# Earlier magnitude sums and weight refills for ring slots 0 and 1 at the start of the binary convolution layers

A Trainium2 kernel in raw Bass, reviewed for correctness before it was run.

## The reference

~~~python
import numpy as np
import jax
import jax.numpy as jnp
def _softmax(x, axis=-1):
    return jax.nn.softmax(x, axis=axis)
def _gelu(x):
    return jax.nn.gelu(x, approximate=True)
def _silu(x):
    return jax.nn.silu(x)
def _sigmoid(x):
    return jax.nn.sigmoid(x)
def _layernorm(x, axis=-1, eps=1e-05):
    m = jnp.mean(x, axis=axis, keepdims=True)
    v = jnp.var(x, axis=axis, keepdims=True)
    return (x - m) / jnp.sqrt(v + eps)
def _scatter_add(tgt, idx, src, axis=0):
    return tgt.at[idx].add(src)
def _segment_sum(src, seg, n):
    return jax.ops.segment_sum(src, seg, n)
kernel_name = 'mk_conv_preact_d4_conv_nhwc32_r2_df3bb2'
def setup_inputs(seed: int=0):
    np.random.seed(seed)
    _w = jnp.asarray
    def _rec_inputs():
        import jax
        import jax.numpy as jnp
        _gk = jax.random.key(seed)
        x = -0.0005207 + 1.001 * jax.random.normal(jax.random.fold_in(_gk, 1), (32, 32, 32, 32), jnp.float32)
        return x
    x = _rec_inputs()
    def _L0_conv_setup():
        import jax, jax.numpy as jnp
        import numpy as np
        EPS = 1e-05
        K = 3
        PAD = 1
        def binarize(x):
            scale = jnp.mean(jnp.abs(x))
            return jnp.sign(x) * scale
        key = jax.random.key(seed)
        k1, k2, k3 = jax.random.split(key, 3)
        B, Cin, Cout, H, W = (32, 32, 32, 32, 32)
        x = jax.random.normal(k1, (B, Cin, H, W), dtype=jnp.float32)
        weight = jax.random.normal(k2, (1, Cout, Cin, H, W, K * K), dtype=jnp.float32)
        bias_p = jax.random.normal(k3, (1, Cout, H, W), dtype=jnp.float32)
        gamma = jnp.ones((Cout,), dtype=jnp.float32)
        beta = jnp.zeros((Cout,), dtype=jnp.float32)
        return {'x': x, 'weight': weight, 'bias_p': bias_p, 'gamma': gamma, 'beta': beta}
    _L0_conv_all = _L0_conv_setup()
    _L0_conv_in = {k: v for k, v in _L0_conv_all.items() if k in ('weight', 'bias_p', 'gamma', 'beta')}
    del _L0_conv_all
    def _L1_conv_setup():
        import jax, jax.numpy as jnp
        import numpy as np
        KERNEL = 3
        PADDING = 1
        def _extract_patches(px, k):
            oh = px.shape[2] - k + 1
            ow = px.shape[3] - k + 1
            cols = [px[:, :, i:i + oh, j:j + ow] for i in range(k) for j in range(k)]
            p = jnp.stack(cols, axis=-1)
            return p.reshape(p.shape[:-1] + (k, k))
        key = jax.random.key(seed)
        k1, k2 = jax.random.split(key)
        x = jax.random.normal(k1, (32, 32, 32, 32), dtype=jnp.float32)
        weights = jax.random.uniform(k2, (32, 32, 32, 32, KERNEL, KERNEL), dtype=jnp.float32)
        return {'x': x, 'weights': weights}
    _L1_conv_all = _L1_conv_setup()
    _L1_conv_in = {k: v for k, v in _L1_conv_all.items() if k in ('weights',)}
    del _L1_conv_all
    def _L2_conv_setup():
        import jax, jax.numpy as jnp
        import numpy as np
        EPS = 1e-05
        K = 3
        PAD = 1
        def binarize(x):
            scale = jnp.mean(jnp.abs(x))
            return jnp.sign(x) * scale
        key = jax.random.key(seed)
        k1, k2, k3 = jax.random.split(key, 3)
        B, Cin, Cout, H, W = (32, 32, 32, 32, 32)
        x = jax.random.normal(k1, (B, Cin, H, W), dtype=jnp.float32)
        weight = jax.random.normal(k2, (1, Cout, Cin, H, W, K * K), dtype=jnp.float32)
        bias_p = jax.random.normal(k3, (1, Cout, H, W), dtype=jnp.float32)
        gamma = jnp.ones((Cout,), dtype=jnp.float32)
        beta = jnp.zeros((Cout,), dtype=jnp.float32)
        return {'x': x, 'weight': weight, 'bias_p': bias_p, 'gamma': gamma, 'beta': beta}
    _L2_conv_all = _L2_conv_setup()
    _L2_conv_in = {k: v for k, v in _L2_conv_all.items() if k in ('weight', 'bias_p', 'gamma', 'beta')}
    del _L2_conv_all
    def _L3_conv_setup():
        import jax, jax.numpy as jnp
        import numpy as np
        B, C, H = (32, 32, 32)
        def _pm_cross_pairs(ks):
            a, b = ([], [])
            for j in range(1, ks):
                for i in range(ks - j):
                    a.append(i)
                    b.append(i + j)
            return (np.array(a, dtype=np.int32), np.array(b, dtype=np.int32))
        key = jax.random.key(seed)
        k1, k2 = jax.random.split(key)
        ia, ib = _pm_cross_pairs(H)
        hk = ia.shape[0] + 2 * H
        x = jax.random.normal(k1, (B, C, H, H), dtype=jnp.float32)
        weight = 0.1 * jax.random.normal(k2, (C, H, hk, H), dtype=jnp.float32)
        return {'x': x, 'weight': weight, 'idx_a': jnp.asarray(ia), 'idx_b': jnp.asarray(ib)}
    _L3_conv_all = _L3_conv_setup()
    _L3_conv_in = {k: v for k, v in _L3_conv_all.items() if k in ('weight', 'idx_a', 'idx_b')}
    del _L3_conv_all
    return {'x': x, 'L0_conv_weight': _L0_conv_in['weight'], 'L0_conv_bias_p': _L0_conv_in['bias_p'], 'L0_conv_gamma': _L0_conv_in['gamma'], 'L0_conv_beta': _L0_conv_in['beta'], 'L1_conv_weights': _L1_conv_in['weights'], 'L2_conv_weight': _L2_conv_in['weight'], 'L2_conv_bias_p': _L2_conv_in['bias_p'], 'L2_conv_gamma': _L2_conv_in['gamma'], 'L2_conv_beta': _L2_conv_in['beta'], 'L3_conv_weight': _L3_conv_in['weight'], 'L3_conv_idx_a': _L3_conv_in['idx_a'], 'L3_conv_idx_b': _L3_conv_in['idx_b']}
def reference(x, L0_conv_weight, L0_conv_bias_p, L0_conv_gamma, L0_conv_beta, L1_conv_weights, L2_conv_weight, L2_conv_bias_p, L2_conv_gamma, L2_conv_beta, L3_conv_weight, L3_conv_idx_a, L3_conv_idx_b):
    import jax
    import jax.numpy as jnp
    def _L0_conv_ref(x, weight, bias_p, gamma, beta):
        import jax, jax.numpy as jnp
        import numpy as np
        EPS = 1e-05
        K = 3
        PAD = 1
        def binarize(x):
            scale = jnp.mean(jnp.abs(x))
            return jnp.sign(x) * scale
        B, C, H, W = x.shape
        xp = jnp.pad(x, ((0, 0), (0, 0), (PAD, PAD), (PAD, PAD)))
        patches = jnp.stack([xp[:, :, i:i + H, j:j + W] for i in range(K) for j in range(K)], axis=-1)
        wb = binarize(weight)[0]
        out = jnp.einsum('bchwk,ochwk->bohw', patches, wb)
        out = out + bias_p
        mean = out.mean(axis=(0, 2, 3), keepdims=True)
        var = out.var(axis=(0, 2, 3), keepdims=True)
        out = gamma[None, :, None, None] * (out - mean) * jax.lax.rsqrt(var + EPS) + beta[None, :, None, None]
        out = jax.nn.relu(out)
        return binarize(out)
    def _L1_conv_ref(x, weights):
        import jax, jax.numpy as jnp
        import numpy as np
        KERNEL = 3
        PADDING = 1
        def _extract_patches(px, k):
            oh = px.shape[2] - k + 1
            ow = px.shape[3] - k + 1
            cols = [px[:, :, i:i + oh, j:j + ow] for i in range(k) for j in range(k)]
            p = jnp.stack(cols, axis=-1)
            return p.reshape(p.shape[:-1] + (k, k))
        px = jnp.pad(x, ((0, 0), (0, 0), (PADDING, PADDING), (PADDING, PADDING)))
        patches = _extract_patches(px, KERNEL)
        out = jnp.einsum('bcwhij,hwocij->bohw', patches, weights)
        return out
    def _L2_conv_ref(x, weight, bias_p, gamma, beta):
        import jax, jax.numpy as jnp
        import numpy as np
        EPS = 1e-05
        K = 3
        PAD = 1
        def binarize(x):
            scale = jnp.mean(jnp.abs(x))
            return jnp.sign(x) * scale
        B, C, H, W = x.shape
        xp = jnp.pad(x, ((0, 0), (0, 0), (PAD, PAD), (PAD, PAD)))
        patches = jnp.stack([xp[:, :, i:i + H, j:j + W] for i in range(K) for j in range(K)], axis=-1)
        wb = binarize(weight)[0]
        out = jnp.einsum('bchwk,ochwk->bohw', patches, wb)
        out = out + bias_p
        mean = out.mean(axis=(0, 2, 3), keepdims=True)
        var = out.var(axis=(0, 2, 3), keepdims=True)
        out = gamma[None, :, None, None] * (out - mean) * jax.lax.rsqrt(var + EPS) + beta[None, :, None, None]
        out = jax.nn.relu(out)
        return binarize(out)
    def _L3_conv_ref(x, weight, idx_a, idx_b):
        import jax, jax.numpy as jnp
        import numpy as np
        B, C, H = (32, 32, 32)
        def _pm_cross_pairs(ks):
            a, b = ([], [])
            for j in range(1, ks):
                for i in range(ks - j):
                    a.append(i)
                    b.append(i + j)
            return (np.array(a, dtype=np.int32), np.array(b, dtype=np.int32))
        cross = x[..., idx_a] * x[..., idx_b]
        feat = jnp.concatenate([x, x * x, cross], axis=-1)
        return jnp.einsum('bcij,cijo->bcio', feat, weight)
    def _gn(v, G=16, eps=1e-05):
        B_, H_, W_, C_ = v.shape
        g = v.reshape(B_, H_, W_, G, C_ // G)
        m = jnp.mean(g, axis=(1, 2, 4), keepdims=True)
        s = jnp.var(g, axis=(1, 2, 4), keepdims=True)
        return ((g - m) / jnp.sqrt(s + eps)).reshape(v.shape)
    def _ln_c(v, eps=1e-06):
        m = jnp.mean(v, axis=-1, keepdims=True)
        s = jnp.var(v, axis=-1, keepdims=True)
        return (v - m) / jnp.sqrt(s + eps)
    def _ln_t(v, eps=1e-05):
        m = jnp.mean(v, axis=-1, keepdims=True)
        s = jnp.var(v, axis=-1, keepdims=True)
        return (v - m) / jnp.sqrt(s + eps)
    def _to_tokens(v):
        B_, H_, W_, C_ = v.shape
        return v.reshape(B_, H_ * W_, C_)
    def _from_tokens(t, like):
        return t.reshape(like.shape)
    x = x + _L0_conv_ref(_gn(x), L0_conv_weight, L0_conv_bias_p, L0_conv_gamma, L0_conv_beta)
    x = x + _L1_conv_ref(_gn(x), L1_conv_weights)
    x = x + _L2_conv_ref(_gn(x), L2_conv_weight, L2_conv_bias_p, L2_conv_gamma, L2_conv_beta)
    x = x + _L3_conv_ref(_gn(x), L3_conv_weight, L3_conv_idx_a, L3_conv_idx_b)
    return x
_drawn_inputs = setup_inputs
def setup_inputs(seed=0):
    import zlib
    import numpy as np
    out = dict(_drawn_inputs(seed))
    spreads = {'L0_conv_gamma': (1.0, 0.2),
     'L0_conv_beta': (0.0, 0.1),
     'L2_conv_gamma': (1.0, 0.6),
     'L2_conv_beta': (0.0, 2.0)}
    factors = {'L2_conv_bias_p': 25.5}
    for name, (base, spread) in spreads.items():
        noise = np.random.default_rng([zlib.crc32(name.encode()), seed]).standard_normal(out[name].shape)
        drawn = base * np.exp(spread * noise) if base else spread * noise
        out[name] = jnp.asarray(drawn.astype(out[name].dtype))
    for name, factor in factors.items():
        out[name] = (out[name] * factor).astype(out[name].dtype)
    return out
~~~

## The kernel before

This version passed the check below.

Parts that the change does not touch are left out, as marked.

~~~python
from contextlib import ExitStack
import concourse.bass as bass
from concourse import mybir
F32 = mybir.dt.float32
F16 = mybir.dt.float16
BF16 = mybir.dt.bfloat16
I32 = mybir.dt.int32
ALU = mybir.AluOpType
ACT = mybir.ActivationFunctionType
X = mybir.AxisListType.X
P = 128
B = C = H = W = 32
G = 4
V = 32 // G
U = 32
ROW = V * B
STATE = U * ROW
TAPS = 3
KC = TAPS * C
KS = 3 * W
CHUNK = V * G * TAPS * C
PAD = U + 2
UC = 2
RING = 4
ACT_ABS = 640
NCHUNK = 8
CU = U // NCHUNK
GN_COUNT = C * H * 2
BN_COUNT = B * H * W
GN_EPS = 1e-5
BN_EPS = 1e-5
HALF_SCALE = 1024.0
PAIRS = W * (W - 1) // 2
FEATS = 2 * W + PAIRS
PT = 4
FT = 1 + PT
FP = PAIRS // PT
ROWS = [2 * W] + PT * [FP]
COLS = [sum(ROWS[:t]) for t in range(FT)]
C4 = 4
NK = V * C // C4
PART = RING * C4 * B
NPART = NK // RING
POS = G * C4
FCOL = POS * B
W3CHUNK = FT * POS * W
CENTRE_AFTER, SCALE_AFTER, HIGH_AFTER, LOW_AFTER = 1, 2, 3, 4
SIGNS_AFTER = (5, 7)
WEIGHTS_AFTER = (2, 3, 6, 7)
ROWS_AFTER = 5
X_PIECES = 5
MASKS = 2
def build(nc, x, w_conv, bias, gamma_beta, w_own, w_pairs, mats, sel_rows, sel_index, own_affine, out):
    ctx = ExitStack()
    with ctx:
        def sb(name, shape, dt):
            return ctx.enter_context(nc.sbuf_tensor(name, shape, dt))
        def sem(name):
            return ctx.enter_context(nc.semaphore(name))
        def sems(name, n):
            return [sem(f"{name}{i}") for i in range(n)]
        state_a = sb("state_a", [P, STATE], F32)
        state_b = sb("state_b", [P, STATE], F32)
        work = sb("work", [P, 2 * STATE], F32)
        norm = work[:, 0:STATE]
        norm16 = norm.bitcast(F16)
        WIN = UC * PAD * B
        window = [work[0:KC, STATE + n * WIN:STATE + (n + 1) * WIN] for n in range(2)]
        SPARE = STATE + 2 * WIN
        zeros = work[0:C, SPARE:SPARE + PAD * B]
        sel_i = work[0:KS, SPARE + PAD * B:SPARE + PAD * B + 2 * FEATS].bitcast(I32).rearrange("p (s n) -> p s n", s=2)
        spare = work[0:1, 2 * STATE - 1:2 * STATE]
        SPARE += PAD * B + 2 * FEATS
        unused = work[0:KC, SPARE:SPARE + CHUNK // 2].bitcast(BF16)
        wring = sb("wring", [P, RING, CHUNK], F32)
        signs = sb("signs", [P, 2, CHUNK], F16)
        bias_sb = [sb(f"bias{m}", [P, U * V], F32) for m in range(2)]
        gb_sb = sb("gb_sb", [P, 4], F32)
        mats_sb = sb("mats_sb", [P, 4, P], F32)
        in_quadrant, everywhere, same_channel, same_pair = (mats_sb[:, n, :] for n in range(4))
        stats = sb("stats", [P, 6, 512], F32)
        red = stats[:, 0:2, :]
        mean, rstd, tmp_a, tmp_b = (stats[:, n, :] for n in range(2, 6))
        PAIR = ROW // 2
        narrow_rstd = rstd[:, ROW:ROW + PAIR]
        x_front = tmp_b[:, 0:ROW]
        u_sums = stats[:, 0:2, :].rearrange("p s n -> p (s n)")
        u_squares = stats[:, 2:4, :].rearrange("p s n -> p (s n)")
        u_squared = [tmp_a[:, 0:ROW], tmp_b[:, 0:ROW]]
        abs_sums = sb("abs_sums", [P, 2 * U], F32)
        row_sums = sb("row_sums", [P, U * V], F32)
        square_sums = sb("square_sums", [P, U], F32)
        abs_sum = sb("abs_sum", [P, 1], F32)
        sc = sb("sc", [P, 32], F32)
        relu_sums = sb("relu_sums", [P, NCHUNK], F32)
        sel = sb("sel", [KS, 2, FEATS], F16)
        row_id = sb("row_id", [KS, 1], F32)
        own = sb("own", [ROWS[0], 2], F32)
        parts = work[0:KS, :].bitcast(F16).rearrange("p (g n) -> p g n", g=G)
        feats = [state_b[0:FP, n * FT * FCOL:(n + 1) * FT * FCOL].rearrange("p (t n) -> p t n", t=FT) for n in range(2)]
        BESIDE = 2 * FT * FCOL
        xn = state_b[:, BESIDE:BESIDE + PART]
        hi_lo = signs[:, 0, 0:2 * PART].rearrange("p (k n) -> p k n", k=2)
        left = state_b[0:FP, BESIDE + PART:BESIDE + PART + 2 * FCOL].rearrange("p (s n) -> p s n", s=2)
        psum = ctx.enter_context(nc.psum_tensor("psum", [P, 8, 512], F32))
        image = nc.dram_tensor("image", (C, PAD, PAD, B), I32, kind="Internal").ap()
        parts_dram = nc.dram_tensor("parts_dram", (G, W, 2, NPART, PART), F16, kind="Internal").ap()
        x_in = sems("x_in", NCHUNK)
        consts_in = sem("consts_in")
        mats_in = sem("mats_in")
        zeros_set = sem("zeros_set")
        border_in = sem("border_in")
        sel_made = sem("sel_made")
        w_in = sems("w_in", RING)
        signs_made = sem("signs_made")
        abs_made = sem("abs_made")
        conv_done = sem("conv_done")
        bank_free = sem("bank_free")
        window_in = sems("window_in", 2)
        image_in = [sems(f"image_in{l}_", NCHUNK) for l in range(3)]
        squares = sems("squares", 4)
        gn_red = sems("gn_red", 4)
        gn_acc = sems("gn_acc", 4)
        gn_sums = sems("gn_sums", 4)
        xn_made = sems("xn_made", 4)
        hi_made = sems("hi_made", 3)
        norm_made = sems("norm_made", 3)
        state_done = sems("state_done", 4)
        abs_red = sems("abs_red", 2)
        abs_total = sems("abs_total", 2)
        rows_summed = sem("rows_summed")
        rows_squared = sem("rows_squared")
        u_row_squared = sem("u_row_squared")
        u_row_summed = sem("u_row_summed")
        tile_free = sems("tile_free", 2)
        bn_sums_in = sems("bn_sums_in", 2)
        bn_sums = sems("bn_sums", 2)
        bn_affine = sems("bn_affine", 2)
        relu_made = sems("relu_made", 2)
        masks_made = sems("masks_made", 2)
        masked = sems("masked", 2)
        relu_red = sems("relu_red", 2)
        relu_total = sems("relu_total", 2)
        inverse = sem("inverse")
        root = sem("root")
        dve_chain = sem("dve_chain")
        act_chain = sem("act_chain")
        transposed = sem("transposed")
        centred = sem("centred")
        hi_split = sem("hi_split")
        lo_split = sem("lo_split")
        parts_out = sem("parts_out")
        parts_in = sem("parts_in")
        first_part_in = sem("first_part_in")
        gathered = sem("gathered")
        left_made = sem("left_made")
        feats_made = sem("feats_made")
        mixed = sem("mixed")
        result_made = sem("result_made")
        out_sem = sem("out_sem")
        block = ctx.enter_context(nc.Block())
        states = [(state_a, state_b), (state_a, state_b), (state_b, state_a)]
        def rows(t, c):
            return t[:, c * CU * ROW:(c + 1) * CU * ROW]
        def one(j):
            return slice(j, j + 1) if isinstance(j, int) else bass.ds(j, 1)
        def load_part(queue, j, k, landed):
            queue.dma_start(parts[k * W:(k + 1) * W, :, bass.ds(j * PART, PART)],
                            parts_dram[:, :, min(k, 1), one(j), :].rearrange("g w o n -> w g (o n)")
                            ).then_inc(landed, 16)
        @block.sync
        def _(sp):
            def load_weights(layer, u, slot):
                if layer < 3:
                    sp.dma_start(wring[0:KC, slot, :], w_conv[layer][u]).then_inc(w_in[slot], 16)
                else:
                    sp.dma_start(wring[0:ROWS[0], slot, 0:POS * W], w_own[u]).then_inc(w_in[slot], 16)
                    sp.dma_start(wring[0:FP, slot, POS * W:W3CHUNK], w_pairs[u]).then_inc(w_in[slot], 16)
            def load_rows(n, u, taps=range(1, TAPS)):
                for tap in taps:
                    sp.dma_start(window[n][tap * C:(tap + 1) * C, :].bitcast(I32),
                                 image[:, bass.ds(u + tap, UC), :, :].rearrange("c u v b -> c (u v b)")
                                 ).then_inc(window_in[n], 16)
            for c in range(NCHUNK):
                sp.dma_start(rows(state_a, c), rows(x, c)).then_inc(x_in[c], 16)
            sp.dma_start(mats_sb[:, :, :], mats).then_inc(mats_in, 16)
            for s in range(RING):
                load_weights(0, s, s)
            sp.wait_ge(zeros_set, 1)
            zi = zeros.bitcast(I32)
            for edge in (0, PAD - 1):
                sp.dma_start(image[:, edge, :, :].rearrange("c v b -> c (v b)"), zi).then_inc(border_in, 16)
                sp.dma_start(image[:, 1:PAD - 1, edge, :],
                             zi[:, 0:U * B].rearrange("c (u b) -> c u b", u=U)).then_inc(border_in, 16)
            sp.wait_ge(border_in, 64)
            for layer in range(3):
                ni = norm.bitcast(I32).rearrange("p (u n) -> p u n", u=U)
                if layer:
                    for n in range(2):
                        sp.wait_ge(window_in[n], 16 * TAPS * 8 * layer)
                    sp.wait_ge(conv_done, U * layer)
                def slot_used(u):
                    if layer == 1:
                        sp.wait_ge(conv_done, U * layer + u + 1)
                    else:
                        sp.wait_ge(signs_made, U * (layer // 2) + u + 1)
                        sp.wait_ge(abs_made, U * (layer // 2) + u + 1)
                def next_weights(u, s):
                    slot_used(u)
                    load_weights(layer, u + RING, s)
                def next_rows(u, it, s):
                    sp.wait_ge(tile_free[s // 2], it + ((U // UC // 2 - 1) * layer + 1))
                    load_rows(s // 2, u + 1 + UC)
                for c in range(NCHUNK):
                    sp.wait_ge(norm_made[layer], c + 1)
                    for g in range(G):
                        sp.dma_start(image[:, 1 + c * CU:1 + (c + 1) * CU, 1 + g * V:1 + (g + 1) * V, :]
                                     .rearrange("c u v b -> c u (v b)"),
                                     ni[g * C:(g + 1) * C, c * CU:(c + 1) * CU, :]).then_inc(image_in[layer][c], 16)
                    if c < 2:
                        sp.wait_ge(image_in[layer][c], 16 * G)
                        load_rows(c, c * UC, range(c, TAPS))
                    if layer != 1 and c == ROWS_AFTER:
                        next_rows(1, 0, 1)
                    if layer != 1 and c in WEIGHTS_AFTER:
                        s = WEIGHTS_AFTER.index(c)
                        next_weights(s, s)
                for c in range(2, NCHUNK):
                    sp.wait_ge(image_in[layer][c], 16 * G)
                for s in range(RING):
                    if layer == 1:
                        next_weights(s, s)
                    if s == 3 or layer == 1 and s == 1:
                        next_rows(s, 0, s)
                with sp.Fori(1, U // RING - 1) as it:
                    for s in range(RING):
                        next_weights(it * RING + s, s)
                        if s % 2:
                            next_rows(it * RING + s, it, s)
                for s in range(RING):
                    slot_used(U - RING + s)
                    load_weights(layer + 1, s, s)
            sp.wait_ge(parts_out, 16)
            for k in range(2):
                load_part(sp, 0, k, first_part_in)
            def store_result(columns):
                sp.dma_start(out[:, columns], state_a[:, columns]).then_inc(out_sem, 16)
            with sp.Fori(0, NPART - 1) as j:
                for s in range(RING):
                    sp.wait_ge(result_made if s % 2 else mixed, j * RING + (s + 1))
                    load_weights(3, j * RING + (s + RING), s)
                    if s % 2:
                        store_result(bass.ds(j * PART + (s - 1) * C4 * B, 2 * C4 * B))
            for s in range(1, RING, 2):
                sp.wait_ge(result_made, NK - RING + s + 1)
                first = (NK - RING + s - 1) * C4 * B
                store_result(slice(first, first + 2 * C4 * B))
            sp.wait_ge(out_sem, 16 * NK // 2)
        @block.gpsimd
        def _(pool):
            pool.memset(zeros, 0.0).then_inc(zeros_set, 1)
            for n, (dst, src) in enumerate([(gb_sb[:, :], gamma_beta),
                                            (bias_sb[0][:, :], bias[0]), (bias_sb[1][:, :], bias[1]),
                                            (sel_i, sel_index), (row_id[:, :], sel_rows),
                                            (own[:, :], own_affine)]):
                pool.dma_start(dst, src).then_inc(consts_in, 16)
            tiles = U // UC // 2
            def copy_rows(n, other_done, reload=True):
                pool.wait_ge(window_in[1 - n], other_done)
                if reload:
                    pool.tensor_tensor(spare, zeros[0:1, 0:1], zeros[0:1, 0:1], ALU.add).then_inc(tile_free[n], 1)
                pool.tensor_copy(window[n][0:C, :], window[1 - n][(TAPS - 1) * C:KC, :]).then_inc(window_in[n], 16)
            for layer in range(3):
                copy_rows(1, 16 * TAPS * (tiles * layer + 1), reload=False)
                with pool.Fori(0, tiles - 1) as it:
                    for n in range(2):
                        pool.wait_ge(conv_done, it * RING + (U * layer + UC * (n + 1)))
                        copy_rows(n, it * (16 * TAPS) + 16 * TAPS * (tiles * layer + 1 + n))
            def store_part(j):
                pool.dma_start(parts_dram[:, :, :, one(j), :].rearrange("g w k o n -> (g w) k (o n)"),
                             hi_lo).then_inc(parts_out, 16)
            pool.wait_ge(lo_split, 1)
            store_part(0)
            pool.wait_ge(parts_out, 16)
            load_part(pool, 0, 2, parts_in)
            with pool.Fori(0, NPART - 1) as j:
                pool.wait_ge(lo_split, j + 2)
                store_part(j + 1)
                pool.wait_ge(parts_out, j * 16 + 32)
                for k in range(3):
                    load_part(pool, j + 1, k, parts_in)
        CONSTS = 16 * 6
        @block.scalar
        def _(act):
            chain = [0]
            def link(ins):
                chain[0] += 1
                ins.then_inc(act_chain, 1)
            def square(layer):
                st, scratch = states[layer]
                for c in range(NCHUNK):
                    if layer == 0:
                        act.wait_ge(x_in[c], 16)
                    else:
                        act.wait_ge(state_done[0], c + 1)
                    act.activation(rows(scratch, c), rows(st, c), ACT.Square).then_inc(squares[layer], 1)
            def take_root(out, inv, nth):
                act.wait_ge(inverse, nth)
                act.activation(out, inv, ACT.Sqrt).then_inc(root, 1)
            def signs_of(s):
                act.activation(signs[0:KC, s % 2, :], wring[0:KC, s, :], ACT.Sign).then_inc(signs_made, 1)
            def magnitudes(m, u, col, s, width):
                act.wait_ge(signs_made, u + U * m)
                return act.activation(unused[:, 0:width], wring[0:KC, s, CHUNK - width:CHUNK], ACT.Abs,
                                      accum_out=abs_sums[0:KC, col])
            for layer in range(3):
                st, scratch = states[layer]
                if layer < 2:
                    square(layer)
                if layer != 1:
                    for u in range(2):
                        act.wait_ge(w_in[u], 16 * (8 * layer + 1))
                        if layer:
                            act.wait_ge(conv_done, U * layer)
                        signs_of(u)
                if layer < 2:
                    take_root(narrow_rstd, tmp_a[:, 0:PAIR], 2 * layer + 1)
                else:
                    take_root(rstd, tmp_a, 4)
                if layer == 1:
                    def square_u(u, s):
                        act.wait_ge(bank_free, u + (RING + U * layer + 1))
                        act.activation(u_squared[s], scratch[:, bass.ds(u * ROW, ROW)],
                                       ACT.Square).then_inc(u_row_squared, 1)
                    for s in range(2):
                        square_u(s, s)
                    with act.Fori(1, U // 2) as it:
                        for s in range(2):
                            act.wait_ge(u_row_summed, it * 2 + (s - 1))
                            square_u(it * 2 + s, s)
                    continue
                m = layer // 2
                hi = norm16.rearrange("p (u v k b) -> p u v k b", u=U, v=V, k=2)[:, :, :, 0, :]
                t = scratch[:, :].rearrange("p (u v b) -> p u v b", u=U, v=V)
                for c in range(NCHUNK):
                    act.wait_ge(xn_made[layer], c + 1)
                    us = slice(c * CU, (c + 1) * CU)
                    act.activation(hi[:, us], t[:, us], ACT.Copy).then_inc(hi_made[layer], 1)
                    if 1 <= c <= RING:
                        u = c - 1
                        act.wait_ge(w_in[u], 16 * (8 * layer + 1))
                        if u or m:
                            act.wait_ge(abs_made, U * m + u)
                        act.activation(unused, wring[0:KC, u, :], ACT.Abs,
                                       accum_out=abs_sums[0:KC, u:u + 1]).then_inc(abs_made, 1)
                    if c in SIGNS_AFTER:
                        u = 2 + SIGNS_AFTER.index(c)
                        act.wait_ge(conv_done, U * layer + u - 1)
                        signs_of(u)
                def square_row(u, col):
                    if m or not isinstance(u, int) or u:
                        act.wait_ge(rows_squared, u + U * m)
                    act.wait_ge(bank_free, u + (RING + U * layer + 1))
                    act.activation(tmp_b[:, 0:ROW], scratch[:, bass.ds(u * ROW, ROW)], ACT.Square,
                                   accum_out=square_sums[:, col]).then_inc(rows_squared, 1)
                for u in range(RING - 2):
                    square_row(u, slice(u, u + 1))
                with act.Fori(1, U // RING) as it:
                    for s in range(RING):
                        act.wait_ge(w_in[s], it * 16 + 16 * (8 * layer + 1))
                        act.wait_ge(conv_done, it * RING + (U * layer + s - 1))
                        magnitudes(m, it * RING + s, bass.ds(it * RING + (U + s), 1), s, ACT_ABS)
                        signs_of(s)
                        square_row(it * RING + (s - 2), bass.ds(it * RING + (s - 2), 1))
                for u in range(U - 2, U):
                    square_row(u, slice(u, u + 1))
                take_root(sc[:, 11:12], sc[:, 15:16], 2 + 3 * m)
                for c in range(NCHUNK):
                    act.wait_ge(bn_affine[m], c + 1)
                    act.activation(rows(scratch, c), rows(scratch, c), ACT.Relu,
                                   accum_out=relu_sums[:, c:c + 1]).then_inc(relu_made[m], 1)
                for c in range(MASKS, NCHUNK):
                    act.wait_ge(relu_made[m], c + 1)
                    act.activation(rows(scratch, c), rows(scratch, c), ACT.Sign).then_inc(masks_made[m], 1)
            for i in range(V):
                act.wait_ge(transposed, i + 1)
                act.activation(norm[:, i * 1024:(i + 1) * 1024], state_a[:, i * 1024:(i + 1) * 1024],
                               ACT.Square).then_inc(squares[3], 1)
            take_root(rstd[:, 0:B], tmp_a[:, 0:B], 6)
            def high(j):
                act.wait_ge(xn_made[3], j + 1)
                act.activation(hi_lo[:, 0, :], xn, ACT.Copy).then_inc(hi_split, 1)
            def copy_left(k, parity, t):
                act.wait_ge(gathered, k * FT + (t + 1))
                n = (parity * FT + t) % 2
                if t == 0:
                    act.activation(left[0:ROWS[0], n, :], psum[0:ROWS[0], 2 + n, :], ACT.Identity,
                                   scale=own[:, 0:1], bias=own[:, 1:2]).then_inc(left_made, 1)
                else:
                    act.activation(left[:, n, :], psum[0:FP, 2 + n, :], ACT.Copy,
                                   scale=1.0 / HALF_SCALE / HALF_SCALE).then_inc(left_made, 1)
            high(0)
            for t in range(FT):
                copy_left(0, 0, t)
            with act.Fori(0, NPART - 1) as j:
                for s in range(RING):
                    for t in range(FT):
                        copy_left(j * RING + (s + 1), (s + 1) % 2, t)
                        if s == 0 and t == HIGH_AFTER:
                            act.wait_ge(parts_out, j * 16 + 16)
                            high(j + 1)
            for k in range(NK - RING + 1, NK):
                for t in range(FT):
                    copy_left(k, k % 2, t)
        @block.vector
        def _(dve):
            chain = [0]
            def link(ins):
                chain[0] += 1
                ins.then_inc(dve_chain, 1)
                dve.wait_ge(dve_chain, chain[0])
            def inverse_root(out, var, tmp, eps, nth):
                link(dve.tensor_scalar(var, var, eps, None, ALU.add))
                dve.reciprocal(tmp, var).then_inc(inverse, 1)
                dve.wait_ge(root, nth)
                link(dve.tensor_tensor(tmp, out, out, ALU.mult))
                link(dve.tensor_tensor(tmp, tmp, var, ALU.mult))
                link(dve.tensor_scalar(tmp, tmp, -0.5, 1.5, ALU.mult, ALU.add))
                link(dve.tensor_tensor(out, out, tmp, ALU.mult))
            dve.memset(sc[:, :], 0.0).then_inc(bank_free, RING)
            link(dve.memset(abs_sums[:, :], 0.0))
            def pairs_of_v(t):
                return t.rearrange("p (u r) -> p r u", r=ROW)
            def pairs_of_u(t):
                return t.rearrange("p (u k b) -> p u b k", u=U // 2, b=B)
            for layer in range(3):
                st, scratch = states[layer]
                by_v = layer < 2
                if by_v:
                    half = U // 2 * ROW
                    if layer == 0:
                        for c in range(X_PIECES):
                            dve.wait_ge(x_in[c], 16)
                        dve.tensor_reduce(x_front, pairs_of_v(st[:, 0:X_PIECES * CU * ROW]), X, ALU.add).then_inc(gn_red[0], 1)
                    for h in range(2):
                        dve.wait_ge(squares[layer], NCHUNK // 2 * (h + 1))
                        dve.tensor_reduce(red[:, 1, h * ROW:(h + 1) * ROW],
                                          pairs_of_v(scratch[:, h * half:(h + 1) * half]), X, ALU.add
                                          ).then_inc(gn_red[layer], 1)
                    dve.wait_ge(gn_acc[layer], 1)
                    dve.tensor_copy(red[:, 0, 0:ROW], psum[:, 4, 0:ROW]).then_inc(gn_red[layer], 1)
                dve.wait_ge(gn_sums[layer], 1)
                if by_v:
                    def each(t):
                        return t[:, 0:PAIR].rearrange("p (q b) -> p q b", b=B)
                    def both(t):
                        return t[:, 0:ROW].rearrange("p (q t b) -> p q t b", t=2, b=B)
                    sums, sums2, ta, tb, rs = (each(t) for t in (psum[:, 5, :], psum[:, 6, :], tmp_a, tmp_b, narrow_rstd))
                    link(dve.tensor_scalar(both(mean), sums.unsqueeze(2).to_broadcast([P, V // 2, 2, B]),
                                           1.0 / GN_COUNT / C, None, ALU.mult))
                    mn = both(mean)[:, :, 0, :]
                else:
                    sums, sums2, mn, ta, tb, rs = psum[:, 5, :], psum[:, 6, :], mean, tmp_a, tmp_b, rstd
                    link(dve.tensor_scalar(mn, sums, 1.0 / GN_COUNT, None, ALU.mult))
                link(dve.tensor_tensor(ta, mn, mn, ALU.mult))
                link(dve.scalar_tensor_tensor(tb, sums2, 1.0 / GN_COUNT, ta, ALU.mult, ALU.subtract))
                inverse_root(rs, tb, ta, GN_EPS, 2 * layer + 1 - layer // 2)
                if by_v:
                    link(dve.tensor_scalar(both(rstd), rs.unsqueeze(2).to_broadcast([P, V // 2, 2, B]),
                                           1.0 if layer else HALF_SCALE, None, ALU.mult))
                else:
                    link(dve.tensor_scalar(rs, rs, HALF_SCALE, None, ALU.mult))
                mn, rs = (t[:, 0:ROW] if by_v else t for t in (mean, rstd))
                dst = norm if layer == 1 else scratch
                halves = norm16.rearrange("p (u v k b) -> p u v k b", u=U, v=V, k=2)
                t4 = scratch[:, :].rearrange("p (u v b) -> p u v b", u=U, v=V)
                for c in range(NCHUNK + 1):
                    if c < NCHUNK:
                        if by_v:
                            view = [rows(t, c).rearrange("p (u r) -> p u r", r=ROW) for t in (st, dst)]
                            m_op, r_op = (t.unsqueeze(1).to_broadcast([P, CU, ROW]) for t in (mn, rs))
                        else:
                            view = [rows(t, c).rearrange("p (u k b) -> p u k b", u=CU // 2, b=B) for t in (st, dst)]
                            m_op, r_op = (t[:, c * CU // 2 * B:(c + 1) * CU // 2 * B]
                                          .rearrange("p (u b) -> p u b", b=B)
                                          .unsqueeze(2).to_broadcast([P, CU // 2, 2 * V, B]) for t in (mn, rs))
                        link(dve.tensor_tensor(view[1], view[0], m_op, ALU.subtract))
                        dve.tensor_tensor(view[1], view[1], r_op, ALU.mult).then_inc(
                            norm_made[1] if layer == 1 else xn_made[layer], 1)
                    if c and layer != 1:
# ... lines 491 to 539 left out
                with dve.Fori(1, U // RING) as it:
                    for s in range(RING):
                        dve.wait_ge(w_in[s], it * 16 + 16 * (8 * layer + 1))
                        dve.tensor_reduce(abs_sums[0:KC, bass.ds(it * RING + s, 1)], wring[0:KC, s, 0:CHUNK - ACT_ABS],
                                          X, ALU.add, apply_absolute_value=True).then_inc(abs_made, 1)
                        evacuate(it * RING + s, s)
                dve.wait_ge(abs_made, U * (m + 1))
                dve.wait_ge(signs_made, U * (m + 1))
                dve.tensor_reduce(abs_sum[0:KC, :], abs_sums[0:KC, :], X, ALU.add).then_inc(abs_red[m], 1)
                dve.wait_ge(rows_summed, U * (m + 1))
                link(dve.tensor_tensor(bias_sq, row_sums[:, :], bias_sb[m][:, :], ALU.mult))
# ... lines 551 to 556 left out
                dve.wait_ge(abs_total[m], 1)
                link(dve.tensor_scalar(sc[:, 0:1], psum[:, 4, 0:1], 1.0 / (KC * U * CHUNK) / HALF_SCALE, None, ALU.mult))
                link(dve.scalar_tensor_tensor(sc[:, 2:3], sc[:, 19:20], sc[:, 0:1], sc[:, 22:23], ALU.mult, ALU.add))
                link(dve.scalar_tensor_tensor(sc[:, 24:25], sc[:, 20:21], sc[:, 0:1], sc[:, 21:22], ALU.mult, ALU.add))
# ... lines 561 to 660 left out
        def _(pe):
            pe.wait_ge(mats_in, 16)
            for layer in range(3):
# ... lines 664 to 698 left out
                with pe.Fori(0, U // RING) as it:
                    for s in range(RING):
                        if s % UC == 0:
                            pe.wait_ge(window_in[s // UC], it * (16 * TAPS) + 16 * TAPS * (8 * layer + 1))
                        if binary:
                            pe.wait_ge(signs_made, it * RING + (U * (layer // 2) + s + 1))
                            wt = signs[0:KC, s % 2, :]
                        else:
                            pe.wait_ge(w_in[s], it * 16 + 16 * (8 * layer + 1))
                            wt = wring[0:KC, s, :]
                        win = window[s // UC].bitcast(F16) if binary else window[s // UC]
                        win = win.rearrange("p (u v n) -> p u v n", u=UC, v=PAD)[:, s % UC, :, :]
# ... lines 711 to 736 left out
                pe.wait_ge(abs_red[m], 1)
                pe.matmul(psum[:, 4, 0:1], everywhere[0:KC, :], abs_sum[0:KC, :], start=True, stop=True).then_inc(abs_total[m], 1)
                pe.wait_ge(bn_sums_in[m], 1)
                pe.matmul(psum[:, 4, 8:10], same_channel, sc[:, 2:4], start=True, stop=True).then_inc(bn_sums[m], 1)
# ... lines 741 to 758 left out
            def mix(k, n, slot, t):
                pe.wait_ge(feats_made, k * FT + (t + 1))
                wt = wring[0:ROWS[t], slot, 0:W3CHUNK].rearrange("p (t c m) -> p t c m", t=FT, c=C4)
                f = feats[n][0:ROWS[t], t, :].rearrange("p (g c b) -> p c g b", g=G, c=C4)
                for c in range(C4):
# ... lines 764 to 768 left out
            def step(k, s, fill, ahead=True):
                n = s % 2
                pe.wait_ge(w_in[s], fill)
                for t in range(FT):
                    if ahead:
# ... lines 774 to 790 left out
def _rearranged(np, inputs):
    x = inputs["x"]
    xs = x.reshape(B, C, H, G, V).transpose(3, 1, 2, 4, 0).reshape(P, STATE)
    w0 = inputs["L0_conv_weight"].reshape(C, C, H, G, V, TAPS, TAPS)
    w0 = w0.transpose(2, 5, 1, 4, 3, 6, 0).reshape(U, KC, CHUNK)
    w1 = inputs["L1_conv_weights"].reshape(G, V, W, C, C, TAPS, TAPS)
    w1 = w1.transpose(2, 5, 4, 1, 6, 0, 3).reshape(U, KC, CHUNK)
    w2 = inputs["L2_conv_weight"].reshape(C, C, G, V, W, TAPS, TAPS)
    w2 = w2.transpose(4, 6, 1, 3, 2, 5, 0).reshape(U, KC, CHUNK)
    b0 = inputs["L0_conv_bias_p"].reshape(C, H, G, V).transpose(2, 0, 1, 3).reshape(P, U * V)
    b2 = inputs["L2_conv_bias_p"].reshape(C, G, V, W).transpose(1, 0, 3, 2).reshape(P, U * V)
    gb = np.stack([np.tile(inputs[n], G) for n in
# ... lines 803 to 812 left out
    right = np.concatenate([own, own, inputs["L3_conv_idx_b"].astype(np.int32)])
    index = np.broadcast_to(np.stack([left, right])[None], (KS, 2, FEATS))
    row = np.where(np.arange(KS) < 2 * W, np.arange(KS) % W, 2 * W).astype(np.float32)[:, None]
    affine = np.repeat(np.array([[0, 1 / HALF_SCALE], [1 / HALF_SCALE ** 2, 0]], np.float32), W, axis=0)
    return {"x": xs, "w0": w0, "w1": w1, "w2": w2, "b0": b0, "b2": b2, "gb": gb, "own3": own3, "pairs3": pairs3, "mats": mats,
            "row": row, "index": index, "affine": affine}
def kernel(**inputs):
    import numpy as np
# ... lines 821 to 825 left out
    a = {k: nc.dram_tensor(f"in_{k}", v.shape, mybir.dt.from_np(v.dtype), kind="ExternalInput").ap()
         for k, v in arrays.items()}
    out = nc.dram_tensor("out_0", (P, STATE), F32, kind="ExternalOutput").ap()
    build(nc, a["x"], [a["w0"], a["w1"], a["w2"]], [a["b0"], a["b2"]], a["gb"], a["own3"], a["pairs3"], a["mats"], a["row"],
          a["index"], a["affine"], out)
    r = run(nc, [{f"in_{k}": v for k, v in arrays.items()}], core_ids=[0])
    got = r.results[0]["out_0"].reshape(G, W, V, C, B)
    return np.ascontiguousarray(got.transpose(4, 3, 0, 2, 1).reshape(B, C, H, W))
~~~

## The change

In layers 0 and 2 the first two weight chunks should leave their ring slots sooner, so that the next chunks load while the group norm is still being computed. The scalar engine takes the full absolute sums of chunks 0 and 1 beside their signs, before the normalisation chunks, through a shared helper `all_magnitudes`. The sync queue refills slots 0 and 1 before it stores the first image chunk. Chunks 2 and 3 keep their sums in the chunk loop, and slots 2 and 3 are still refilled after chunks 6 and 7.

~~~diff
--- before.py
+++ after.py
@@ -45,9 +45,9 @@
 FCOL = POS * B
 W3CHUNK = FT * POS * W
 CENTRE_AFTER, SCALE_AFTER, HIGH_AFTER, LOW_AFTER = 1, 2, 3, 4
 SIGNS_AFTER = (5, 7)
-WEIGHTS_AFTER = (2, 3, 6, 7)
+WEIGHTS_AFTER = (6, 7)
 ROWS_AFTER = 5
 X_PIECES = 5
 MASKS = 2
 def build(nc, x, w_conv, bias, gamma_beta, w_own, w_pairs, mats, sel_rows, sel_index, own_affine, out):
@@ -210,8 +210,11 @@
                     load_weights(layer, u + RING, s)
                 def next_rows(u, it, s):
                     sp.wait_ge(tile_free[s // 2], it + ((U // UC // 2 - 1) * layer + 1))
                     load_rows(s // 2, u + 1 + UC)
+                if layer != 1:
+                    for s in range(2):
+                        next_weights(s, s)
                 for c in range(NCHUNK):
                     sp.wait_ge(norm_made[layer], c + 1)
                     for g in range(G):
                         sp.dma_start(image[:, 1 + c * CU:1 + (c + 1) * CU, 1 + g * V:1 + (g + 1) * V, :]
@@ -222,9 +225,9 @@
                         load_rows(c, c * UC, range(c, TAPS))
                     if layer != 1 and c == ROWS_AFTER:
                         next_rows(1, 0, 1)
                     if layer != 1 and c in WEIGHTS_AFTER:
-                        s = WEIGHTS_AFTER.index(c)
+                        s = 2 + WEIGHTS_AFTER.index(c)
                         next_weights(s, s)
                 for c in range(2, NCHUNK):
                     sp.wait_ge(image_in[layer][c], 16 * G)
                 for s in range(RING):
@@ -312,8 +315,13 @@
             def magnitudes(m, u, col, s, width):
                 act.wait_ge(signs_made, u + U * m)
                 return act.activation(unused[:, 0:width], wring[0:KC, s, CHUNK - width:CHUNK], ACT.Abs,
                                       accum_out=abs_sums[0:KC, col])
+            def all_magnitudes(m, u):
+                if u or m:
+                    act.wait_ge(abs_made, U * m + u)
+                act.activation(unused, wring[0:KC, u, :], ACT.Abs,
+                               accum_out=abs_sums[0:KC, u:u + 1]).then_inc(abs_made, 1)
             for layer in range(3):
                 st, scratch = states[layer]
                 if layer < 2:
                     square(layer)
@@ -322,12 +330,17 @@
                         act.wait_ge(w_in[u], 16 * (8 * layer + 1))
                         if layer:
                             act.wait_ge(conv_done, U * layer)
                         signs_of(u)
+                if layer == 0:
+                    all_magnitudes(0, 0)
+                    all_magnitudes(0, 1)
                 if layer < 2:
                     take_root(narrow_rstd, tmp_a[:, 0:PAIR], 2 * layer + 1)
                 else:
                     take_root(rstd, tmp_a, 4)
+                    all_magnitudes(1, 0)
+                    all_magnitudes(1, 1)
                 if layer == 1:
                     def square_u(u, s):
                         act.wait_ge(bank_free, u + (RING + U * layer + 1))
                         act.activation(u_squared[s], scratch[:, bass.ds(u * ROW, ROW)],
@@ -345,15 +358,11 @@
                 for c in range(NCHUNK):
                     act.wait_ge(xn_made[layer], c + 1)
                     us = slice(c * CU, (c + 1) * CU)
                     act.activation(hi[:, us], t[:, us], ACT.Copy).then_inc(hi_made[layer], 1)
-                    if 1 <= c <= RING:
-                        u = c - 1
-                        act.wait_ge(w_in[u], 16 * (8 * layer + 1))
-                        if u or m:
-                            act.wait_ge(abs_made, U * m + u)
-                        act.activation(unused, wring[0:KC, u, :], ACT.Abs,
-                                       accum_out=abs_sums[0:KC, u:u + 1]).then_inc(abs_made, 1)
+                    if 1 <= c <= 2:
+                        act.wait_ge(w_in[c + 1], 16 * (8 * layer + 1))
+                        all_magnitudes(m, c + 1)
                     if c in SIGNS_AFTER:
                         u = 2 + SIGNS_AFTER.index(c)
                         act.wait_ge(conv_done, U * layer + u - 1)
                         signs_of(u)
~~~

## The check

The check is the build for the chip, then a run in the instruction-level simulator with its race detector on. The run must end, and the outputs must be finite and agree with the reference within bounds. The ways it can end:

A. it passes
B. a data race: two accesses to the same memory (SBUF, PSUM or DRAM) that nothing orders, a PSUM bank conflict among them
C. a semaphore race: a wait that different increments can meet, or an increment or clear that is not ordered with a wait and can change what the wait sees
D. deadlock or hang: instructions wait on each other for ever, whether the build finds the cycle, the simulator stops, or the run times out
E. NaN or inf turns up in an output or on the way
F. wrong values: finite, but they differ from the reference by more than the check allows
G. a read of memory that was never written or still holds another tile's data, or an access out of bounds
H. the build refuses the kernel: no space, an operand or instruction that the hardware rules do not allow, or a check of the builder such as low-precision accumulation
I. the chip stops the program with an error

## The review, before the run

**`abs_sums` in layer 0 (least trust).** The vector engine opens with `link(dve.memset(abs_sums[:, :], 0.0))`, which covers all 128 partitions and 64 columns. `link` increments `dve_chain`, and the vector engine alone waits on that semaphore.

The scalar engine now runs `all_magnitudes(0, 0)` and `all_magnitudes(0, 1)` before `take_root(narrow_rstd, ...)`. They write `abs_sums[0:KC, u:u + 1]` through `accum_out`, so partitions 0–95 of columns 0 and 1 have two writers.

The scalar engine's waits up to that point are these:
- `square(0)` waits on `x_in[c]`.
- The signs wait on `w_in[0]` and `w_in[1]`.
- `all_magnitudes(0, 0)` waits on nothing, because `u or m` is 0.
- `all_magnitudes(0, 1)` waits on `abs_made >= 1`, which the scalar engine raised itself.

The `x` and first weight DMAs are issued by sync before any wait of its own, so they carry no order from the vector engine either. The first wait on vector work is `act.wait_ge(inverse, 1)` inside `take_root`, which comes after both writes.

In the old code the sums stood behind `act.wait_ge(xn_made[layer], c + 1)` with `c >= 1`, and that ordered them after the memset. The move drops that edge. In practice the memset ends long before eight chunks of `x` have landed and been squared, so the numbers would probably be right. A detector that follows semaphore order still sees two unordered writes.

**`abs_sums` and `unused` in layer 2.** Here the calls follow `take_root(rstd, tmp_a, 4)`. `inverse` 4 comes after the vector engine's layer 0 wait `dve.wait_ge(signs_made, U * (m + 1))` and its reduction of `abs_sums`. Both the old read of `abs_sums` and the last layer 0 write of `unused` are therefore ordered. Safe.

**`unused` inside a layer.** Each call after the first waits for `abs_made >= U * m + u`, so the previous write has completed. The region ends at column 16288 of 16384 and clears the windows, `zeros`, `sel_i` and `spare`. Safe.

**`abs_made` counts.** The scalar engine gives 1 to 4 in order: two before the loop, then u = 2 and 3 at c = 1 and 2. The vector engine gives the remaining 28, which makes 32 per binary layer. Its first one belongs to the loop after normalisation. The omitted lines should consume `hi_made`, whose later chunks follow all four scalar sums. Sync's early waits ask for 1 and 2, or 33 and 34 in layer 2, and only scalar increments can meet them.

**`wring` refills.** `next_weights(0, 0)` and `(1, 1)` wait for both `signs_made` and `abs_made`, and binary matmuls read `signs`, not `wring`. The scalar sums of chunks 0 and 1 are covered by the `w_in[u]` wait of the signs. Chunks 2 and 3 wait on `w_in[c + 1]`. `s = 2 + WEIGHTS_AFTER.index(c)` gives slots 2 and 3, so each slot is still refilled once before the loop. `w_in` still counts eight loads per slot per layer.

**Deadlock.** In layer 0 sync blocks until the scalar engine has done squares, signs and two sums, which need only DMAs already issued. In layer 2 it also waits through `inverse` 4, that is, on group-norm statistics that need no image store from sync. At c = 5 and 7 the signs for u = 2 and 3 need `conv_done` +1 and +2. Those need windows and signs that are already available. No cycle found.

**Numerics and shapes.** The same sums go to the same columns with the same operands. Nothing new for the build to refuse.

Chances: A 6%, B 87%, C 2%, D 2%, E 0.5%, F 1%, G 0.5%, H 0.5%, I 0.5%.

Forecast: B

## The result

The version failed with a data race.

~~~text
RaceCondition: Single-core race (core 0)
WRITE(abs_sums) without proper synchronization with prior op WRITE(abs_sums) which is DVE instruction #2, but this WRITE is only synchronized with DVE instructions through #0.
Prior Instruction I-1453 : DVE Memset out=[dt.float32@abs_sums_set:[[64, 128], [1, 64]]] mode=Const constant=0  update:S[dve_chain]++1
Current Instruction I-807 : ACT Activation out=[dt.bfloat16@work_set+29504:[[32768, 96], [1, 3072]], dt.float32@abs_sums_set:[[64, 96], [1, 1]]] in=[dt.float32@wring_set:[[12288, 96], [1, 3072]], 0, 1, 0] func=ActivationFunctionType.Abs  update:S[abs_made]++1
~~~

## The repair

A later version passed the same check. Against the failing version:

~~~diff
--- before.py
+++ after.py
@@ -107,18 +107,19 @@
         parts_dram = nc.dram_tensor("parts_dram", (G, W, 2, NPART, PART), F16, kind="Internal").ap()
         x_in = sems("x_in", NCHUNK)
         consts_in = sem("consts_in")
         mats_in = sem("mats_in")
         zeros_set = sem("zeros_set")
         border_in = sem("border_in")
         sel_made = sem("sel_made")
         w_in = sems("w_in", RING)
         signs_made = sem("signs_made")
+        sums_cleared = sem("sums_cleared")
         abs_made = sem("abs_made")
         conv_done = sem("conv_done")
         bank_free = sem("bank_free")
         window_in = sems("window_in", 2)
         image_in = [sems(f"image_in{l}_", NCHUNK) for l in range(3)]
         squares = sems("squares", 4)
         gn_red = sems("gn_red", 4)
         gn_acc = sems("gn_acc", 4)
         gn_sums = sems("gn_sums", 4)
@@ -326,18 +327,19 @@
                 if layer < 2:
                     square(layer)
                 if layer != 1:
                     for u in range(2):
                         act.wait_ge(w_in[u], 16 * (8 * layer + 1))
                         if layer:
                             act.wait_ge(conv_done, U * layer)
                         signs_of(u)
                 if layer == 0:
+                    act.wait_ge(sums_cleared, 1)
                     all_magnitudes(0, 0)
                     all_magnitudes(0, 1)
                 if layer < 2:
                     take_root(narrow_rstd, tmp_a[:, 0:PAIR], 2 * layer + 1)
                 else:
                     take_root(rstd, tmp_a, 4)
                     all_magnitudes(1, 0)
                     all_magnitudes(1, 1)
                 if layer == 1:
@@ -431,19 +433,19 @@
             def inverse_root(out, var, tmp, eps, nth):
                 link(dve.tensor_scalar(var, var, eps, None, ALU.add))
                 dve.reciprocal(tmp, var).then_inc(inverse, 1)
                 dve.wait_ge(root, nth)
                 link(dve.tensor_tensor(tmp, out, out, ALU.mult))
                 link(dve.tensor_tensor(tmp, tmp, var, ALU.mult))
                 link(dve.tensor_scalar(tmp, tmp, -0.5, 1.5, ALU.mult, ALU.add))
                 link(dve.tensor_tensor(out, out, tmp, ALU.mult))
             dve.memset(sc[:, :], 0.0).then_inc(bank_free, RING)
-            link(dve.memset(abs_sums[:, :], 0.0))
+            dve.memset(abs_sums[:, :], 0.0).then_inc(sums_cleared, 1)
             def pairs_of_v(t):
                 return t.rearrange("p (u r) -> p r u", r=ROW)
             def pairs_of_u(t):
                 return t.rearrange("p (u k b) -> p u b k", u=U // 2, b=B)
             for layer in range(3):
                 st, scratch = states[layer]
                 by_v = layer < 2
                 if by_v:
                     half = U // 2 * ROW
~~~

## Which parts matter

Each of these was run through the same check:

- only the part of the repair at lines 116 to 116 (from `abs_made = sem("abs_made")`) of the failing version: failed with a data race, as before
- the repair without its part at lines 335 to 335 (from `all_magnitudes(0, 0)`) of the failing version: failed with a data race, as before
- the repair without its part at lines 440 to 440 (from `link(dve.memset(abs_sums[:, :], 0.0))`) of the failing version: deadlocked ("DeadlockException: Deadlock detected! / simulate(): machine quiescent with 22 timeline(s) still parked — deadlock: /   core 0 I-1479: parked on SemWait { wait: SyncWait { sync_type: semaphore, id: 205, ant_name: Some("root"), wait_mode: sem_ge_imm, wait_value: Some(1), wait_reg: None }, receive_overhead_ns: 7 }")

## Why

The fault is the place of two new calls in layer 0. `all_magnitudes(0, 0)` and `all_magnitudes(0, 1)` now stand before `take_root(narrow_rstd, ...)`, and each writes a column of `abs_sums` through `accum_out=abs_sums[0:KC, u:u + 1]`. The vector engine also writes that buffer, with `link(dve.memset(abs_sums[:, :], 0.0))` near the start of its block.

No semaphore leads from the memset to those writes. `link` raises `dve_chain` and waits for it on the vector engine. The scalar code shown never waits on `dve_chain`.

Before the first sum, the scalar engine passes these waits:
- `x_in[c]` for eight chunks, inside `square(0)`.
- `w_in[0]` and `w_in[1]`, before the two signs.

All of these are raised by DMAs that sync issues before its first wait, `sp.wait_ge(zeros_set, 1)`, so they carry no vector work. `all_magnitudes(0, 0)` adds no wait, because `if u or m:` is false. The first scalar wait on a vector increment is `act.wait_ge(inverse, nth)` in `take_root`, which comes later.

The message matches. The prior write is the memset of 128 partitions by 64 columns that updates `dve_chain`. It is DVE instruction #2, which fits its place after the memset of `sc`. The current write is an Abs activation on 96 partitions and one column. It has no offset in `abs_sums` or `wring`, so it is column 0 and slot 0. Its scratch output at 29504 is `unused`: 14752 fp32 columns, doubled for bf16. "Only synchronized with DVE instructions through #0" says that the scalar engine had learned of no vector instruction. That points to layer 0, since the layer 2 call follows the wait for `inverse` 4.

In the version before, the sum for chunk 0 stood at c = 1, behind `take_root` and `act.wait_ge(xn_made[layer], c + 1)`. Both waits are met by vector instructions that follow the memset and its `dve_chain` wait. The ordering came as a side effect of that position, and the move lost it.

The repair adds a direct edge. `dve.memset(abs_sums[:, :], 0.0).then_inc(sums_cleared, 1)` raises a new semaphore, and `act.wait_ge(sums_cleared, 1)` stands before both calls. One wait serves both, because the scalar engine issues them in order. This cures the fault: the sum cannot start until the memset has completed.

The runs of parts show that both halves are needed:
- The declaration alone still races.
- Without the scalar wait, the race remains.
- Without the changed memset, nothing raises `sums_cleared` and the run deadlocks.

In that deadlock the printed wait is for `root` at 1, which is the vector engine's `dve.wait_ge(root, nth)` in layer 0. In scalar code order, `act.wait_ge(sums_cleared, 1)` comes first and the `Sqrt` that raises `root` comes after it, in `take_root`. The vector engine therefore waits for the scalar engine, which waits for an increment that does not exist. The scalar engine's own parked wait is not printed; it follows from the code.

The repaired memset no longer uses `link`, so the vector engine stops waiting on it directly. An indirect order remains: the vector engine waits for `root`, which the scalar engine raises only after passing `sums_cleared`.

The sync refills, `WEIGHTS_AFTER`, the layer 2 calls and the sums left in the chunk loop are untouched by the repair, so they are no part of the fault. Moving the two layer 0 calls behind `take_root`, as in layer 2, should also restore the order (not run), but it would start the sums later.

The evidence does not settle whether the memset could ever land late enough to damage a sum. The message names only column 0; that column 1 raced too is read from the code.

## On a chip

Nothing on a chip would order the two writes either: the Trainium skill's "Trainium Architecture — The Big Picture" says engines run in parallel and synchronise only through semaphores. The code suggests that harm is unlikely in practice, since the memset waits for nothing while the sum follows eight loads, eight squares and two sign passes. If the memset did land late, it would zero the sums of chunk 0 or 1 and make the weight scale too small, but no chip run is shown.

## The review in hindsight

The review was right in letter, buffer and engine pair. The deciding step was to list every scalar wait before the moved call ("The scalar engine's waits up to that point are these") and to ask of each who raises it. It did not stop at the scalar waits: it also checked that the `x` and weight DMAs are issued by sync "before any wait of its own", which rules out an indirect path from the vector engine.

It then compared with the old position behind `xn_made` and named that as the lost edge. It also kept apart "the numbers would probably be right" and what a detector accepts, so likely timing did not soften the forecast. Its finding that the layer 2 calls were safe fits the repair, which leaves them alone and passes. No real flaw shows.

## What to carry to other kernels

When an instruction moves earlier on its engine, list the waits it used to stand behind and ask which reads and writes of other engines they covered, one-time clears at kernel start included. An `accum_out` target is a write like any other and needs an order after the memset of its buffer, even when the memset seems certain to be long finished. A semaphore that only the producing engine waits on gives, by itself, no order to another engine. A wait on a new semaphore needs its increment in the same change: here the wait without the increment deadlocked, and with the wait left out the race remained.
